# A change to a kernel

A Trainium2 kernel in raw Bass. Each change is traced through the code before it is run; then its result is given, and at the end why.

## The inputs

From the reference program:

~~~python
kernel_name = 'mk_flamingo_gated_d4_seqx_r8_94ecb7'
~~~

The reference program's inputs, by name, type and shape:

~~~text
x: float32 [64, 128, 128]
ctx_512: float32 [64, 77, 64]
g_xattn: float32 [4]
g_ffn: float32 [4]
L0_xattn_Wq: float32 [128, 128]
L0_xattn_Wkv: float32 [256, 64]
L0_xattn_Wo: float32 [128, 128]
L0_ffn_Wg: float32 [4, 128]
L0_ffn_bg: float32 [4]
L0_ffn_Wi: float32 [512, 128]
L0_ffn_Wo: float32 [128, 512]
L0_ffn_A: float32 [4, 4, 128]
L0_ffn_B: float32 [4, 512, 4]
L1_xattn_Wq: float32 [128, 1024]
L1_xattn_Wk: float32 [64, 1024]
L1_xattn_Wv: float32 [64, 1024]
L1_xattn_Wo: float32 [1024, 128]
L1_xattn_bo: float32 [128]
L1_ffn_Wg: float32 [128, 8]
L1_ffn_W1: float32 [8, 128, 512]
L1_ffn_W3: float32 [8, 128, 512]
L1_ffn_W2: float32 [8, 512, 128]
L2_xattn_Wq: float32 [128, 128]
L2_xattn_bq: float32 [128]
L2_xattn_Wk: float32 [64, 128]
L2_xattn_bk: float32 [128]
L2_xattn_Wv: float32 [64, 128]
L2_xattn_bv: float32 [128]
L2_xattn_Wo: float32 [128, 128]
L2_xattn_bo: float32 [128]
L2_ffn_gate_w: float32 [16, 128]
L2_ffn_w_gate: float32 [16, 128, 64]
L2_ffn_w_up: float32 [16, 128, 64]
L2_ffn_w_down: float32 [16, 64, 128]
L2_ffn_ws_gate: float32 [128, 64]
L2_ffn_ws_up: float32 [128, 64]
L2_ffn_ws_down: float32 [64, 128]
L3_xattn_ln1_g: float32 [128]
L3_xattn_ln1_b: float32 [128]
L3_xattn_ln2_g: float32 [128]
L3_xattn_ln2_b: float32 [128]
L3_xattn_a1_wq: float32 [16, 128, 32]
L3_xattn_a1_wk: float32 [16, 128, 32]
L3_xattn_a1_wv: float32 [16, 128, 32]
L3_xattn_a1_li1_w: float32 [512, 128]
L3_xattn_a1_li1_b: float32 [128]
L3_xattn_a1_lnx_g: float32 [128]
L3_xattn_a1_lnx_b: float32 [128]
L3_xattn_a1_lny_g: float32 [128]
L3_xattn_a1_lny_b: float32 [128]
L3_xattn_a1_ln3_g: float32 [128]
L3_xattn_a1_ln3_b: float32 [128]
L3_xattn_a1_li2_w: float32 [128, 512]
L3_xattn_a1_li2_b: float32 [512]
L3_xattn_a1_li3_w: float32 [512, 128]
L3_xattn_a1_li3_b: float32 [128]
L3_xattn_a2_wq: float32 [16, 128, 32]
L3_xattn_a2_wk: float32 [16, 64, 32]
L3_xattn_a2_wv: float32 [16, 64, 32]
L3_xattn_a2_li1_w: float32 [512, 128]
L3_xattn_a2_li1_b: float32 [128]
L3_xattn_a2_lnx_g: float32 [128]
L3_xattn_a2_lnx_b: float32 [128]
L3_xattn_a2_lny_g: float32 [64]
L3_xattn_a2_lny_b: float32 [64]
L3_xattn_a2_ln3_g: float32 [128]
L3_xattn_a2_ln3_b: float32 [128]
L3_xattn_a2_li2_w: float32 [128, 512]
L3_xattn_a2_li2_b: float32 [512]
L3_xattn_a2_li3_w: float32 [512, 128]
L3_xattn_a2_li3_b: float32 [128]
L3_ffn_cn_w1: float32 [128, 128]
L3_ffn_cn_b1: float32 [128]
L3_ffn_cn_w2: float32 [128, 64]
L3_ffn_cn_b2: float32 [64]
L3_ffn_cn_w3: float32 [64, 32]
L3_ffn_cn_b3: float32 [32]
L3_ffn_cn_w4: float32 [32, 1]
L3_ffn_cn_b4: float32 [1]
L3_ffn_gc_w1: float32 [128, 64]
L3_ffn_gc_b1: float32 [64]
L3_ffn_gc_w2: float32 [64, 32]
L3_ffn_gc_b2: float32 [32]
L3_ffn_gc_w3: float32 [32, 1]
L3_ffn_gc_b3: float32 [1]
L3_ffn_adaptive_range: float32 [1]
~~~

## The kernel

This version passes the check below. Parts that the changes do not touch are left out, as marked.

~~~python
from contextlib import ExitStack
import numpy as np
import concourse.bass as bass
from concourse import mybir
F32 = mybir.dt.float32
F16 = mybir.dt.float16
U32 = mybir.dt.uint32
ALU = mybir.AluOpType
ACT = mybir.ActivationFunctionType
AX = mybir.AxisListType.X
P = 128
HEADS = 16
KEYS = 77
CTX = 64
LN_EPS = 1e-5
BANK = 512
SPLIT = 64.0
SPLIT_EXP = 1024.0
AHEAD = 4
CHUNK = 4
class It:
    def __init__(self, b, half, par):
        self.b, self.half, self.par = b, half, par
def skewed(eng, n, steps, lead):
    lead = min(lead, n)
    last = max(lag for _, lag in steps)
    assert lead % 2 == 0 and n % 2 == 0 and (n == lead or lead >= last + 2)
    def peeled(ts):
        for t in ts:
            for step, lag in steps:
                if 0 <= t - lag < n:
                    step(It(t - lag, (t - lag) // 2, (t - lag) % 2))
    peeled(range(lead))
    if n > lead:
        with eng.Fori(lead // 2, n // 2) as pair:
            for u in range(2):
                for step, lag in steps:
                    step(It(pair * 2 + (u - lag), pair + (u - lag) // 2, (u - lag) % 2))
    peeled(range(n, n + last))
def first_of(it):
    return isinstance(it.b, int) and it.b == 0
def numbered(name, step, count, lag):
    return {f"{name}{c}": (lambda it, c=c: step(it, c), lag) for c in range(count)}
def later(steps, names):
    for name in names.split():
        steps[name] = (steps[name][0], steps[name][1] + 1)
def in_order(steps, names):
    assert sorted(steps) == sorted(names.split())
    return [steps[name] for name in names.split()]
def nth(it, per=1, c=None, ago=0, back=0):
    value = it.b * per + ((per - 1 if c is None else c) + 1 - back - ago * per)
    return None if isinstance(value, int) and value <= 0 else value
def loads(it, per=1):
    return (it.half + 1) * (16 * per)
class Stage:
    def __init__(self, nc, name):
        self.nc, self.name, self.sems, self.ctx = nc, name, [], ExitStack()
    def __enter__(self):
        return self
    def sb(self, name, shape, dtype=F32):
        return self.ctx.enter_context(self.nc.sbuf_tensor(f"{self.name}_{name}", list(shape), dtype))
    def sb2(self, name, shape, dtype=F32):
        return [self.sb(f"{name}{i}", shape, dtype) for i in range(2)]
    def ps(self, name):
        return self.ctx.enter_context(self.nc.psum_tensor(f"{self.name}_{name}", [P, BANK], F32))
    def sem(self, name):
        s = self.ctx.enter_context(self.nc.semaphore(f"{self.name}_{name}"))
        self.sems.append(s)
        return s
    def sem2(self, name):
        return [self.sem(f"{name}{i}") for i in range(2)]
# ... lines 72 to 80 left out
class LnFront:
    def __init__(self, st, g, ps_xT):
        self.g, self.ps_xT = g, ps_xT
        self.stats, self.mv = st.sb2("stats", [P, 6]), st.sb2("mv", [P, 2])
        self.ve, self.rstd = st.sb2("ve", [P, 1]), st.sb2("rstd", [P, 1])
        self.xn, self.xT = st.sb2("xn", [P, P]), st.sb2("xT", [P, P])
        self.s_mv, self.s_ve = st.sem("s_mv"), st.sem("s_ve")
        self.s_rstd, self.s_xn = st.sem("s_rstd"), st.sem("s_xn")
        self.s_turned, self.s_xT = st.sem("s_turned"), st.sem("s_xT")
# ... lines 90 to 111 left out
    def normalize(self, dve, it):
# ... lines 113 to 123 left out
        pe.transpose(self.ps_xT, self.xn[it.par][:, :], self.g.ident[:, :]).then_inc(self.s_turned, 1)
    def fetch(self, act, it, used, per=1):
        act.wait_ge(self.s_turned, nth(it))
        if (due := nth(it, per=per, ago=2)) is not None:
# ... lines 128 to 147 stand in the diff
    def view(self, c):
        n = self.first[c + 1] - self.first[c]
        return self.banks[c][:, 0:n * self.keys].rearrange("p (h t) -> p h t", t=self.keys)
    def maximum(self, dve, it, c):
# ... lines 152 to 156 left out
    def shift(self, dve, it, c):
        a, b = self.first[c], self.first[c + 1]
        dve.wait_ge(self.s_max, nth(it, self.nb, c))
        if (due := nth(it, self.nc_, ago=2)) is not None:
            dve.wait_ge(self.s_turn, due)
        dve.tensor_tensor(self.probs[it.par][:, a:b, :], self.view(c),
                          self.mx[it.par][:, a:b].unsqueeze(2).to_broadcast([P, b - a, self.keys]),
                          ALU.subtract).then_inc(self.s_shift, 1)
    def exponential(self, act, it, c):
# ... lines 166 to 168 left out
        act.activation(v, v, ACT.Exp, scale=self.scale).then_inc(self.s_exp, 1)
    def turn(self, pe, it, c, ready=None, ready_per=None):
        bank = max(k for k in range(self.nb) if self.first[k] < CHUNK * (c + 1))
        if ready is None:
# ... lines 173 to 179 stand in the diff
                                self.probs[it.par][:, CHUNK * c + k, :], self.g.ident[:, :])
# ... lines 181 to 190 stand in the diff
    def remainder(self, dve, it, c):
        dve.wait_ge(self.s_fetch, nth(it, self.nc_, c))
# ... lines 193 to 201 stand in the diff
            else:
                products = ((self.probsT, values_of(h)),)
            for i, (p, v) in enumerate(products):
                last = pe.matmul(out_of(h), p[c % 2][:, cols], v, start=(i == 0), stop=(i == len(products) - 1))
        last.then_inc(self.s_values, 1)
# ... lines 207 to 212 stand in the diff
        wq_s, wk_s, wv_s, wo_s = (st.sb("wq", [P, P]), st.sb("wk", [CTX, P]), st.sb("wv", [CTX, P]),
                                  st.sb("wo", [P, P]))
        bqkv_s, bo_s, bvo_s = st.sb("bqkv", [P, 3]), st.sb("bo", [P, P]), st.sb("bvo", [P, P])
        s_bvo, s_bias = st.sem("s_bvo"), st.sem("s_bias")
# ... lines 217 to 223 stand in the diff
        pa, po, py = st.ps("pa"), st.ps("po"), st.ps("py")
        q_p, k_p, v_p = pa[:, P:2 * P], pa[:, 2 * P:2 * P + KEYS], pa[0:KEYS, 3 * P:4 * P]
        v_heads = v_p.rearrange("p (h d) -> p h d", d=D)
# ... lines 227 to 234 stand in the diff
        weights = [(wq_s[:, :], wq), (wk_s[:, :], wk), (wv_s[:, :], wv), (wo_s[:, :], wo)]
        if biased:
            weights += [(bqkv_s[:, 0:1], bq), (bqkv_s[:, 1:2], bk), (bqkv_s[:, 2:3], bv),
                        (bo_s[:, :], bo.partition_broadcast(P))]
        all_weights = 16 * len(weights)
        with nc.Block() as block:
            @block.sync
            def _(sp):
                for dst, src in weights:
                    sp.dma_start(dst, src).then_inc(s_w, 16)
                def context(it):
                    if (due := nth(it, ago=2)) is not None:
                        sp.wait_ge(s_kv, due)
                    sp.dma_start(ctxT[it.par][:, :], g.ctxT_d[:, bass.ds(it.b, 1), :].rearrange("c b t -> c (b t)")).then_inc(s_ctx[it.par], 16)
                skewed(sp, g.B, [(context, 0)], 2)
            @block.gpsimd
            def _(pool):
# ... lines 252 to 257 stand in the diff
                        pool.wait_ge(sm.s_scores, due)
                    pool.tensor_tensor(keys[it.par][:, :, :],
                                       kT[it.par][:, :].unsqueeze(1).to_broadcast([P, HEADS, KEYS]),
                                       g.head8[:, :].unsqueeze(2).to_broadcast([P, HEADS, KEYS]),
                                       ALU.mult).then_inc(s_keys, 1)
# ... lines 263 to 270 left out
                skewed(pool, g.B, steps, 6)
            @block.tensor
            def _(pe):
# ... lines 274 to 277 left out
                def keys_values(it):
                    p = it.par
                    pe.wait_ge(s_ctx[it.par], loads(it))
# ... lines 281 to 291 left out
                def score(it, c):
# ... lines 293 to 295 left out
                    if (due := nth(it, 3, c, back=3)) is not None:
                        pe.wait_ge(sm.s_shift, due)
                    pe.matmul(scores[c][:, 0:(b - a) * KEYS], qT[it.par][:, :],
                              keys[it.par][:, a:b, :].rearrange("p h t -> p (h t)"),
                              start=True, stop=True).then_inc(sm.s_scores, 1)
                def weigh(it, c):
                    if c == 0:
# ... lines 303 to 310 stand in the diff
                        pe.wait_ge(s_x, due)
                    pe.transpose(oT_p, o_s[it.par][:, :], g.ident[:, :]).then_inc(s_oTp, 1)
                def output(it):
                    pe.wait_ge(s_oT, nth(it))
                    pe.matmul(y_p, oT[it.par][:, :], wo_s[:, :], start=True, stop=True).then_inc(s_y, 1)
                steps = {**numbered("turn_p", lambda it, c: sm.turn(pe, it, c), 4, 3), **numbered("score", score, 3, 2),
                         **numbered("weigh", weigh, 4, 3), "keys_values": (keys_values, 1), "queries": (queries, 1),
                         "turn_o": (turn_o, 4), "output": (output, 4)}
                skewed(pe, g.B, in_order(steps, "turn_p0 turn_p1 score0 turn_p2 score1 weigh0 turn_p3 weigh1 turn_o keys_values "
                                                "score2 output weigh2 weigh3 queries"), 6)
            @block.scalar
            def _(act):
                act.wait_ge(s_w, all_weights)
                def project(it):
# ... lines 325 to 328 left out
                        act.wait_ge(s_keys, due)
                    if biased:
                        act.activation(kT[p][:, :], k_p, ACT.Identity, bias=bqkv_s[:, 1:2]).then_inc(s_kT, 1)
                    else:
                        act.copy(kT[p][:, :], k_p).then_inc(s_kT, 1)
# ... lines 334 to 340 stand in the diff
                    if (due := nth(it, 3, ago=2)) is not None:
                        act.wait_ge(sm.s_scores, due)
                    if biased:
                        act.activation(qT[p][:, :], q_p, ACT.Identity, bias=bqkv_s[:, 0:1]).then_inc(s_qT, 1)
                    else:
                        act.copy(qT[p][:, :], q_p).then_inc(s_qT, 1)
                def fetch_o(it):
# ... lines 348 to 350 left out
                    act.copy(oT[it.par][:, :], oT_p).then_inc(s_oT, 1)
                steps = {**numbered("fetch_p", lambda it, c: sm.fetch(act, it, c), 4, 3),
                         **numbered("exp", lambda it, c: sm.exponential(act, it, c), 3, 2),
                         "fetch_o": (fetch_o, 4), "project": (project, 1), "fetch_values": (fetch_values, 1), "fetch_q": (fetch_q, 1)}
                later(steps, "exp2")
                skewed(act, g.B, in_order(steps, "fetch_p0 fetch_p1 exp2 fetch_p2 fetch_p3 fetch_o exp0 project fetch_values "
                                                 "exp1 fetch_q"), 6)
            @block.vector
            def _(dve):
# ... lines 360 to 365 left out
                def divide(it):
# ... lines 367 to 370 left out
                    dve.reciprocal(recip[p][:, :], o_p[:, :, D]).then_inc(s_recip, 1)
# ... lines 372 to 374 left out
                    dve.tensor_tensor(o_s[p][:, :].rearrange("p (h d) -> p h d", d=D), o_p[:, :, 0:D],
                                      recip[p][:, :].unsqueeze(2).to_broadcast([P, HEADS, D]),
                                      ALU.mult).then_inc(s_o, 1)
                def statistics(it):
                    if isinstance(it.b, int) and it.b == AHEAD:
                        dve.wait_ge(g.s_x_rest, 16)
# ... lines 381 to 387 stand in the diff
                    if biased:
                        dve.wait_ge(s_bo, nth(it))
                    dve.wait_ge(s_y, nth(it))
                    dve.wait_ge(ln.s_xn, nth(it))
                    dve.scalar_tensor_tensor(x, y_p, g.gates[:, gate:gate + 1], x, ALU.mult, ALU.add).then_inc(s_x, 1)
# ... lines 393 to 401 stand in the diff
    def __init__(self, st, g, ps_xT, split=True):
        self.g, self.ps_xT, self.split = g, ps_xT, split
        self.stats, self.mv = st.sb("stats", [P, GROUP, 6]), st.sb2("mv", [P, GROUP, 2])
        self.ve, self.rstd = st.sb2("ve", [P, GROUP]), st.sb2("rstd", [P, GROUP])
        self.xn, self.xT = st.sb2("xn", [P, GROUP * P]), st.sb2("xT", [P, GROUP * P])
        self.s_mv, self.s_ve, self.s_rstd = st.sem("s_mv"), st.sem("s_ve"), st.sem("s_rstd")
        self.s_xn, self.s_turned, self.s_xT = st.sem("s_xn"), st.sem("s_turned"), st.sem("s_xT")
        if split:
            self.xhi, self.xlo = st.sb2("xhi", [P, GROUP * P], F16), st.sb2("xlo", [P, GROUP * P], F16)
            self.s_hi, self.s_lo = st.sem("s_hi"), st.sem("s_lo")
# ... lines 412 to 433 left out
    def normalize(self, dve, it):
# ... lines 435 to 449 left out
    def fetch(self, act, it, used, per=1):
# ... lines 451 to 453 left out
        act.copy(self.xT[it.par][:, :], self.ps_xT[:, :]).then_inc(self.s_xT, 1)
        if self.split:
            act.wait_ge(self.s_xT, nth(it))
            act.activation(self.xhi[it.par][:, :], self.xT[it.par][:, :], ACT.Copy, scale=SPLIT).then_inc(self.s_hi, 1)
    def remainder(self, dve, it):
        dve.wait_ge(self.s_hi, nth(it))
        dve.scalar_tensor_tensor(self.xlo[it.par][:, :], self.xT[it.par][:, :], SPLIT, self.xhi[it.par][:, :],
                                 ALU.mult, ALU.subtract).then_inc(self.s_lo, 1)
class Router:
    def __init__(self, st, g, experts, front, ps, wg, bias=None):
        E = self.E = experts
        self.g, self.front, self.ps, self.wg, self.bias = g, front, ps, wg, bias
        self.logits, self.act_in = st.sb("logits", [P, GROUP, E]), st.sb("act_in", [P, GROUP, E])
        self.act_out, self.sel = st.sb("act_out", [P, GROUP, E]), st.sb("sel", [P, GROUP, E])
        self.same, self.above = st.sb("same", [P, GROUP, E, E]), st.sb("above", [P, GROUP, E, E])
        self.before = st.sb("before", [P, E, E])
        self.rank, self.one = st.sb("rank", [P, GROUP, E]), st.sb("one", [P, GROUP])
        self.w = st.sb2("route", [P, GROUP, E])
        self.s_before, self.s_logits, self.s_in, self.s_less, self.s_out, self.s_w = [
            st.sem(n) for n in ("s_before", "s_logits", "s_in", "s_less", "s_out", "s_route")]
# ... lines 474 to 488 left out
    def fetch(self, dve, it):
# ... lines 490 to 493 left out
        src = self.ps[:, 0:GROUP * E].rearrange("p (j e) -> p j e", e=E)
        if self.bias is None:
            last = dve.tensor_copy(self.logits[:, :, :], src)
        else:
            last = dve.tensor_tensor(self.logits[:, :, :], src,
# ... lines 499 to 542 left out
def l0_ffn(nc, g, a):
    E, R, F = 4, 4, 512
    FT = F // P
    n = g.B // GROUP
    with Stage(nc, "l0f") as st:
# ... lines 548 to 551 left out
        hi, lo = st.sb("hi", [P, E, F], F16), st.sb("lo", [P, E, F], F16)
# ... lines 553 to 559 left out
        s_w, s_low, s_we = st.sem("s_w"), st.sem("s_low"), st.sem("s_we")
# ... lines 561 to 564 left out
        with nc.Block() as block:
            @block.sync
            def _(sp):
                for dst, src in weights:
                    sp.dma_start(dst, src).then_inc(s_w, 16)
# ... lines 570 to 581 left out
            def _(pe):
# ... lines 583 to 585 left out
                def hidden(it, j, e):
# ... lines 587 to 589 left out
                    if (due := nth(it, 4 * GROUP, 4 * j + e, back=4)) is not None:
# ... lines 591 to 594 left out
                def turn(it, j):
                    pe.wait_ge(s_hs, nth(it, GROUP, j))
                    if (due := nth(it, GROUP, j, back=1)) is not None:
# ... lines 598 to 601 left out
                def down(it, j):
                    pe.wait_ge(s_hT, nth(it, GROUP, j))
                    if (due := nth(it, GROUP, j, back=1)) is not None:
# ... lines 605 to 609 left out
                steps = {**numbered("hidden", lambda it, c: hidden(it, c // E, c % E), GROUP * E, 2),
                         **numbered("turn", turn, GROUP, 2), **numbered("down", down, GROUP, 2),
                         "turn_x": (lambda it: fr.turn(pe, it), 1), "score": (lambda it: rt.score(pe, it), 1)}
                later(steps, "turn3 down2 down3")
                skewed(pe, n, in_order(steps, "hidden0 hidden1 hidden2 turn3 hidden3 down2 turn_x hidden4 hidden5 score turn0 "
# ... lines 615 to 617 left out
            def _(act):
                for e in range(E):
                    act.wait_ge(s_we, e + 1)
                    act.activation(hi[:, e, :], we[:, e, :], ACT.Copy, scale=SPLIT).then_inc(s_whi, 1)
                def relu_(it, j, e):
# ... lines 623 to 625 left out
                    if (due := nth(it, 3 * GROUP, 3 * j + 2, back=3)) is not None:
                        act.wait_ge(s_pair, due)
                    act.activation(relu[e][:, :], ps_h[e][:, :], ACT.Relu,
                                   scale=rt.w[it.par][:, j, e:e + 1]).then_inc(s_relu, 1)
                def fetch_hT(it, j):
                    act.wait_ge(s_hTp, nth(it, GROUP, j))
                    if (due := nth(it, GROUP, j, back=2)) is not None:
                        act.wait_ge(s_y, due)
                    act.copy(hT[j % 2][:, :], ps_hT[:, :]).then_inc(s_hT, 1)
                steps = {**numbered("relu", lambda it, c: relu_(it, c // E, c % E), GROUP * E, 2),
                         **numbered("fetch", fetch_hT, GROUP, 2), "fetch_x": (lambda it: fr.fetch(act, it, s_h, 4 * GROUP), 1),
                         "exp": (lambda it: rt.function(act, it, ACT.Exp), 1)}
                later(steps, "fetch3")
                skewed(act, n, in_order(steps, "relu0 relu1 relu2 relu3 fetch3 fetch_x relu4 relu5 relu6 relu7 fetch0 relu8 relu9 "
                                               "relu10 relu11 fetch1 exp relu12 relu13 relu14 relu15 fetch2"), 6)
            @block.vector
            def _(dve):
# ... lines 643 to 646 left out
                for e in range(E):
                    dve.wait_ge(s_whi, e + 1)
                    dve.scalar_tensor_tensor(lo[:, e, :], we[:, e, :], SPLIT, hi[:, e, :], ALU.mult, ALU.subtract).then_inc(s_wlo, 1)
                dve.wait_ge(rt.s_before, 2)
                def scores(it):
                    dve.wait_ge(rt.s_out, nth(it))
                    rt.reciprocal_of_sum(dve, rt.act_out, times=SPLIT ** -2)
# ... lines 654 to 671 left out
                def total(it, j):
                    dve.wait_ge(s_pair, nth(it, 3 * GROUP, 3 * j + 1))
                    if (due := nth(it, GROUP, j, back=2)) is not None:
# ... lines 675 to 678 left out
                steps = {**numbered("pair", lambda it, c: pair(it, c // 2, c % 2), 2 * GROUP, 2), **numbered("total", total, GROUP, 2),
                         **numbered("add", add, GROUP, 2), "normalize": (lambda it: fr.normalize(dve, it), 1),
                         "statistics": (lambda it: fr.statistics(dve, it), 0), "remainder": (lambda it: fr.remainder(dve, it), 1),
                         "logits": (lambda it: rt.fetch(dve, it), 1), "less_maximum": (lambda it: rt.less_maximum(dve, it), 1),
                         "scores": (scores, 1), "choose": (choose, 1)}
                later(steps, "add2 add3")
                steps = in_order(steps, "normalize pair0 pair1 total0 add2 statistics pair2 pair3 total1 remainder add3 logits "
                                        "pair4 less_maximum pair5 total2 scores add0 pair6 pair7 total3 choose add1")
                skewed(dve, n, steps, 6)
TILE = 512
def l1_rows(g):
    tokens = g.B * P
    return 8 * tokens + 8 * TILE
def l1_ffn(nc, g, a):
    E, F = 8, 512
    FT = F // P
    n = g.B // GROUP
    tokens = g.B * P
    TILES = 2 * tokens // TILE + E
    CHOICES = 2 * GROUP
    with Stage(nc, "l1f") as st:
        wg, w13, w2 = st.sb("wg", [P, E]), st.sb2("w13", [P, 2, F]), st.sb("w2", [P, E, FT * P])
        split = st.sb("split", [P, E, 2, 2 * F], F16)
        parts, down_w = st.sb2("parts", [P, 2, 2 * F], F16), st.sb2("down", [P, FT * P])
# ... lines 703 to 710 left out
def route_tokens(nc, g, a, outer, n, E, F, TILES, wg, w13, w2, split, slots, route, table, s_g, s_w13, s_w2, s_whi, s_wlo):
# ... lines 712 to 715 left out
    with Stage(nc, "l1r") as st:
# ... lines 717 to 731 left out
        with nc.Block() as block:
# ... lines 733 to 794 left out
            def _(act):
                def round_weights(e):
                    act.wait_ge(s_w13[e], 32)
                    act.activation(split[:, e, 0, :], w13[e % 2][:, :, :].rearrange("p i f -> p (i f)"), ACT.Copy,
                                   scale=SPLIT).then_inc(s_whi, 1)
                def fetch(it):
# ... lines 801 to 803 left out
                    act.copy(fr.xT[it.par][:, :], ps_xT[:, :]).then_inc(fr.s_xT, 1)
# ... lines 805 to 811 left out
            def _(dve):
                dve.wait_ge(rt.s_before, 2)
                def split_weights(e):
                    dve.wait_ge(s_whi, e + 1)
                    dve.scalar_tensor_tensor(split[:, e, 1, :], w13[e % 2][:, :, :].rearrange("p i f -> p (i f)"), SPLIT,
                                             split[:, e, 0, :], ALU.mult, ALU.subtract).then_inc(s_wlo, 1)
                def normalize(it):
# ... lines 819 to 911 left out
def run_experts(nc, g, outer, E, F, TILES, w2, split, parts, down_w, table):
    FT = F // P
    W = TILE
    xs = g.xs
    with Stage(nc, "l1e") as st:
# ... lines 917 to 922 left out
        s_x, s_parts, s_down_w, s_out = st.sem2("s_x"), st.sem2("s_parts"), st.sem2("s_down_w"), st.sem2("s_out")
        s_turned, s_hi, s_lo, s_up, s_silu, s_gated, s_y, s_fetched = [
            st.sem(k) for k in ("s_turned", "s_hi", "s_lo", "s_up", "s_silu", "s_gated", "s_y", "s_fetched")]
        with nc.Block() as block:
            @block.sync
            def _(sp):
                rows = {}
                def load(it):
# ... lines 931 to 940 left out
                    sp.dma_start(parts[p][:, :, :], split[:, bass.ds(e, 1), :, :].rearrange("p o k f -> p (o k) f")).then_inc(s_parts[p], 16)
# ... lines 942 to 990 left out
            def _(act):
                def high(it):
# ... lines 993 to 996 left out
                    act.activation(xhi[p][:, :], ps_xT[:, :], ACT.Copy, scale=SPLIT).then_inc(s_hi, 1)
                def silu_(it, t):
# ... lines 999 to 1001 left out
                    act.activation(silu[t % 2][:, :], ps_1[t % 2][:, :], ACT.Silu, scale=SPLIT ** -2).then_inc(s_silu, 1)
                def fetch(it):
# ... lines 1004 to 1007 left out
                    act.copy(y_out[p][:, :], ps_y[p][:, :]).then_inc(s_fetched, 1)
# ... lines 1009 to 1012 left out
            def _(dve):
                def low(it):
                    p = it.par
                    dve.wait_ge(s_hi, nth(it))
                    dve.scalar_tensor_tensor(xlo[p][:, :], ps_xT[:, :], SPLIT, xhi[p][:, :], ALU.mult, ALU.subtract).then_inc(s_lo, 1)
# ... lines 1018 to 1058 left out
def l2_ffn(nc, g, a):
# ... lines 1060 to 1064 left out
    with Stage(nc, "l2f") as st:
# ... lines 1066 to 1076 left out
        s_w, s_pass = st.sem("s_w"), st.sem("s_pass")
# ... lines 1078 to 1083 left out
        with nc.Block() as block:
            @block.sync
            def _(sp):
                for dst, src in weights:
                    sp.dma_start(dst, src).then_inc(s_w, 16)
# ... lines 1089 to 1160 left out
            def _(act):
                def fetch_x(it):
                    fr.fetch(act, it, s_up, K)
                    if first_of(it):
                        act.wait_ge(s_w, 16 * len(weights))
                        for (hi, lo), routed, shared in ((parts[0], gate_w, sg), (parts[1], up_w, su)):
                            act.activation(hi[:, 0:E * M], routed[:, :], ACT.Copy, scale=SPLIT).then_inc(s_whi, 1)
                            act.activation(hi[:, E * M:], shared[:, :], ACT.Copy, scale=SPLIT).then_inc(s_whi, 1)
                def silu_(it, k):
# ... lines 1170 to 1173 left out
                    act.activation(silu[k % 2][:, 0:w], ps_g[k % 2][:, 0:w], ACT.Silu,
                                   scale=SPLIT ** -2).then_inc(s_silu, 1)
                def fetch_hT(it, k):
# ... lines 1177 to 1179 left out
                    if k % CH == 2:
                        act.copy(hT[k % 2][0:M, 0:P], ps_hT[0:M, 0:P]).then_inc(s_hT, 1)
                    else:
                        act.copy(hT[k % 2][:, :], ps_hT[:, :]).then_inc(s_hT, 1)
# ... lines 1184 to 1191 left out
            def _(dve):
                def remainder(it):
                    if first_of(it):
                        n_parts = 0
                        for (hi, lo), routed, shared in ((parts[0], gate_w, sg), (parts[1], up_w, su)):
                            for cols, w in ((slice(0, E * M), routed), (slice(E * M, E * M + M), shared)):
                                n_parts += 1
                                dve.wait_ge(s_whi, n_parts)
                                dve.scalar_tensor_tensor(lo[:, cols], w[:, :], SPLIT, hi[:, cols],
                                                         ALU.mult, ALU.subtract).then_inc(s_wlo, 1)
                    fr.remainder(dve, it)
# ... lines 1203 to 1237 left out
def l1_xattn(nc, g, a):
    D = 64
    PAIRS = HEADS // 2
    HELD = [6, 6, 4]
    W = CTX + 1
    scale = float(D) ** -0.5
    with Stage(nc, "l1x") as st:
# ... lines 1245 to 1253 left out
        scores = [st.ps(f"scores{i}") for i in range(3)]
        turned = [st.ps(f"turned{i}") for i in range(2)]
        pa, po, py = st.ps("pa"), st.ps("po"), st.ps("py")
        o_p = po[:, 0:CHUNK * W].rearrange("p (h e) -> p h e", e=W)
        y_p = py[:, 0:P]
        ln = LnFront(st, g, pa[:, 0:P])
        sm = Softmax(st, g, scores, HELD, KEYS, scale, turned, split=True)
        s_w, s_ctx, s_set = st.sem("s_w"), st.sem2("s_ctx"), st.sem("s_set")
# ... lines 1262 to 1266 left out
        with nc.Block() as block:
            @block.sync
            def _(sp):
                for dst, src in weights:
                    sp.dma_start(dst, src).then_inc(s_w, 16)
                sp.wait_ge(s_set, 4)
                def context(it):
# ... lines 1274 to 1279 left out
                    sp.dma_start(pair_ctx[p][0:CTX, 0:KEYS], one).then_inc(s_ctx[p], 16)
                    sp.dma_start(pair_ctx[p][CTX:P, KEYS:2 * KEYS], one).then_inc(s_ctx[p], 16)
                    sp.dma_start(ctx1[p][:, 0:CTX], g.ctx_d[:, bass.ds(it.b, 1), :].rearrange("t b c -> t (b c)")).then_inc(s_ctx[p], 16)
# ... lines 1283 to 1295 left out
            def _(pe):
                pe.wait_ge(s_w, 16 * len(weights))
                banks = [scores[0], scores[1], turned[0], turned[1]]
# ... lines 1299 to 1323 left out
                def score(it, c):
                    pe.wait_ge(s_ctx[it.par], loads(it, 3))
# ... lines 1326 to 1363 left out
            def _(act):
                for i, (bank, dst) in enumerate([(scores[0], qk[:, 0:BANK]), (scores[1], qk[:, BANK:2 * BANK]),
# ... lines 1366 to 1368 left out
                    act.copy(dst, bank[:, :]).then_inc(s_fused, 1)
                def round_context(it):
                    act.wait_ge(s_ctx[it.par], loads(it, 3))
                    if (due := nth(it, 4, ago=2)) is not None:
                        act.wait_ge(sm.s_values, due)
                    act.activation(ctx_hi[it.par][:, :], ctx1[it.par][:, :], ACT.Copy, scale=SPLIT).then_inc(s_chi, 1)
                def fetch_q(it, c):
# ... lines 1376 to 1378 left out
                    act.copy(qT[it.par][:, 4 * c:4 * c + 4, :].rearrange("p i t -> p (i t)"), pa[:, :]).then_inc(s_qT, 1)
                def fetch_o(it, c):
# ... lines 1381 to 1383 left out
                    act.copy(oT[it.par][:, 4 * c:4 * c + 4, :].rearrange("p i t -> p (i t)"), py[:, :]).then_inc(s_oT, 1)
# ... lines 1385 to 1391 left out
            def _(dve):
                dve.wait_ge(s_w, 16 * len(weights))
                dve.tensor_scalar(bo[:, :], bo[:, :], g.gates[:, 1:2], None, ALU.mult).then_inc(s_gated_bo, 1)
                def divide(it, c):
# ... lines 1396 to 1399 left out
                    dve.reciprocal(recip[p][:, 4 * c:4 * c + 4], o_p[:, :, CTX]).then_inc(s_recip, 1)
# ... lines 1401 to 1424 left out
class Norm:
    def __init__(self, st, g, name, rows, width):
        self.g, self.rows, self.width = g, rows, width
        self.stats, self.mv = st.sb(f"{name}_st", [rows, 6]), st.sb2(f"{name}_mv", [rows, 2])
        self.ve, self.rstd = st.sb2(f"{name}_ve", [rows, 1]), st.sb2(f"{name}_rs", [rows, 1])
        self.s_mv, self.s_ve, self.s_rstd, self.s_hat, self.s_pass = [
            st.sem(f"{name}_{k}") for k in ("s_mv", "s_ve", "s_rstd", "s_hat", "s_pass")]
# ... lines 1432 to 1451 left out
    def hat(self, dve, it, src, dst):
        p = it.par
        dve.wait_ge(self.s_rstd, nth(it))
        dve.tensor_scalar(dst, src, self.mv[p][:, 0:1], self.rstd[p][:, 0:1], ALU.subtract, ALU.mult).then_inc(self.s_hat, 1)
def l3_attention(nc, g, a, name, pre, first):
    D = 32
    G4 = P // D
    J = HEADS // G4
    T = P if first else KEYS
    C = P if first else CTX
    scale = float(D) ** -0.5
    with Stage(nc, name) as st:
# ... lines 1464 to 1470 left out
        keys = st.sb2("keys", [P, J, G4, T])
        if not first:
            vhi, vlo = st.sb2("vhi", [T, HEADS * D], F16), st.sb2("vlo", [T, HEADS * D], F16)
            s_vhi, s_vlo = st.sem("s_vhi"), st.sem("s_vlo")
# ... lines 1475 to 1477 left out
        scores = [st.ps(f"scores{i}") for i in range(4)]
        turned = [st.ps(f"turned{i}") for i in range(2)]
        pa, po = st.ps("pa"), st.ps("po")
        sm = Softmax(st, g, scores, [4] * 4, T, scale, turned, split=not first)
# ... lines 1482 to 1487 left out
        s_w, s_ctx, s_mask, s_x1 = st.sem("s_w"), st.sem2("s_ctx"), st.sem("s_later"), st.sem("s_x1")
# ... lines 1489 to 1501 left out
        with nc.Block() as block:
            @block.sync
            def _(sp):
                for dst, src in weights:
                    sp.dma_start(dst, src).then_inc(s_w, 16)
                if not first:
                    def context(it):
                        if (due := nth(it, ago=2)) is not None:
                            sp.wait_ge(ny.s_hat, due)
                        sp.dma_start(ctx_in[it.par][:, :], g.ctx_d[:, bass.ds(it.b, 1), :].rearrange("t b c -> t (b c)")).then_inc(s_ctx[it.par], 16)
# ... lines 1512 to 1546 left out
            def _(pe):
# ... lines 1548 to 1581 left out
                def weigh(it, c):
# ... lines 1583 to 1586 left out
                    def values_of(h):
                        cols = slice(h * D, (h + 1) * D)
                        return vals[it.par][:, cols] if first else (vhi[it.par][:, cols], vlo[it.par][:, cols])
# ... lines 1590 to 1611 left out
            def _(act):
                act.wait_ge(s_w, all_weights)
                def fetch_x(it):
# ... lines 1615 to 1621 left out
                    src = pa[:, 0:P] if first else pa[0:CTX, P:P + KEYS]
                    act.activation(yT[p][:, :], src, ACT.Identity, bias=col[0:C, 3:4], scale=col[0:C, 2:3]).then_inc(s_xT, 1)
                def fetch_q(it):
# ... lines 1625 to 1627 left out
                    act.copy(qT[it.par][:, :, :].rearrange("p j t -> p (j t)"), pa[:, :]).then_inc(s_qT, 1)
                def fetch_k(it):
# ... lines 1630 to 1632 left out
                    act.copy(kT[it.par][:, :, :].rearrange("p j t -> p (j t)"), pa[:, 0:J * T]).then_inc(s_kT, 1)
                def fetch_v(it):
# ... lines 1635 to 1637 left out
                    if first:
                        act.copy(vals[it.par][:, :], pa[0:T, :]).then_inc(s_vals, 1)
                    else:
                        act.activation(vhi[it.par][:, :], pa[0:T, :], ACT.Copy, scale=SPLIT).then_inc(s_vhi, 1)
                def fetch_o(it):
# ... lines 1643 to 1645 left out
                    act.activation(oT[it.par][:, :, :].rearrange("p j t -> p (j t)"), po[:, :], ACT.Copy,
                                   scale=1.0 if first else 1.0 / (SPLIT * SPLIT_EXP)).then_inc(s_oT, 1)
# ... lines 1648 to 1656 left out
            def _(dve):
# ... lines 1658 to 1676 left out
                def stats_z(it):
                    n3.statistics(dve, it, z(it))
                    dve.wait_ge(s_ctx[it.par], loads(it))
# ... lines 1680 to 1686 left out
                def value_remainder(it):
                    dve.wait_ge(s_vhi, nth(it))
# ... lines 1689 to 1696 left out
                def divide(it):
# ... lines 1698 to 1706 left out
                    dve.tensor_tensor(o_s[p][:, :].rearrange("p (h d) -> p h d", d=D), po[:, :].rearrange("p (h d) -> p h d", d=D),
                                      recip[p][:, :].unsqueeze(2).to_broadcast([P, HEADS, D]), ALU.mult).then_inc(s_o, 1)
# ... lines 1709 to 1728 left out
class GroupNorm:
    def __init__(self, st, g, name):
        self.g, self.stats, self.mv = g, st.sb(f"{name}_st", [P, GROUP, 6]), st.sb2(f"{name}_mv", [P, GROUP, 2])
        self.ve, self.rstd = st.sb2(f"{name}_ve", [P, GROUP]), st.sb2(f"{name}_rs", [P, GROUP])
        self.s_mv, self.s_ve, self.s_rstd, self.s_hat, self.s_pass = [
            st.sem(f"{name}_{k}") for k in ("s_mv", "s_ve", "s_rstd", "s_hat", "s_pass")]
# ... lines 1735 to 1762 left out
def l3_mlp(nc, g, a, name, pre, first):
    F = 4 * P
    FT = F // P
    W = GROUP * P
    n = g.B // GROUP
    with Stage(nc, name) as st:
# ... lines 1769 to 1777 left out
        s_w, s_turn, s_yT, s_h, s_hT, s_y, s_a1, s_a2, s_sum, s_m, s_done = [
            st.sem(k) for k in ("s_w", "s_turn", "s_yT", "s_h", "s_hT", "s_y", "s_a1", "s_a2", "s_sum", "s_m", "s_done")]
# ... lines 1780 to 1791 left out
        with nc.Block() as block:
            @block.sync
            def _(sp):
                for dst, src in weights:
                    sp.dma_start(dst, src).then_inc(s_w, 16)
# ... lines 1797 to 1847 left out
            def _(act):
                act.wait_ge(s_w, all_weights)
                def fetch(it):
# ... lines 1851 to 1853 left out
                    act.activation(yT[it.par][:, :], ps_t[:, :], ACT.Identity, bias=col[:, 1:2], scale=col[:, 0:1]).then_inc(s_yT, 1)
# ... lines 1855 to 1895 left out
def l3_ffn(nc, g, a):
# ... lines 1897 to 1900 left out
    W = GROUP * P
    with Stage(nc, "l3f") as st:
# ... lines 1903 to 1921 left out
        s_w, s_const, s_const2 = st.sem("s_w"), st.sem("s_const"), st.sem("s_const2")
# ... lines 1923 to 1936 left out
        with nc.Block() as block:
            @block.sync
            def _(sp):
                for dst, src in weights:
                    sp.dma_start(dst, src).then_inc(s_w, 16)
# ... lines 1942 to 1952 left out
            def _(pe):
# ... lines 1954 to 1980 left out
                def layer1(it, k):
# ... lines 1982 to 1987 left out
                    src = fr.xT[it.par] if k == 0 else uT[k]
                    pe.matmul(ps_b[k][:, :], w1[:, :], src[:, :], start=True, stop=True).then_inc(s_h1p[k], 1)
# ... lines 1990 to 2013 left out
            def _(act):
                def fetch(it, k):
# ... lines 2016 to 2018 left out
                    act.copy(uT[k][:, :], ps_a[k][:, :]).then_inc(s_uT[k], 1)
# ... lines 2020 to 2034 left out
                def tanh(it, k):
# ... lines 2036 to 2038 left out
                    act.activation(th[k][:, :], ps_a[k][:, 0:GROUP], ACT.Tanh, bias=half[:, 0:1], scale=0.5).then_inc(s_th[k], 1)
                def fetch_mean(it):
                    act.wait_ge(s_meanp, nth(it))
                    act.copy(mean[:, :], ps_g[:, 0:GROUP]).then_inc(s_mean, 1)
# ... lines 2043 to 2051 left out
                def global3(it):
# ... lines 2053 to 2055 left out
                    act.activation(gth[:, :], ps_g[:, 0:GROUP], ACT.Tanh, bias=half[:, 1:2], scale=0.5).then_inc(s_gth, 1)
# ... lines 2057 to 2066 left out
            def _(dve):
# ... lines 2068 to 2079 left out
                def couple(it, k):
# ... lines 2081 to 2086 left out
                    src = u[k][it.par][:, :].rearrange("p (j d) -> p j d", d=P)
# ... lines 2088 to 2090 left out
                    dve.tensor_tensor(t, src, cp[k][:, :].unsqueeze(2).to_broadcast([P, GROUP, P]), ALU.mult).then_inc(s_tw[k], 1)
# ... lines 2092 to 2109 left out
                def normalize(it):
# ... lines 2111 to 2124 left out
    g.B = a["x"].shape[1]
    g.ctxT_d, g.ctx_d = a["ctxT"], a["ctx"]
    with ExitStack() as ctx:
        def sb(name, shape):
            return ctx.enter_context(nc.sbuf_tensor(name, shape, F32))
# ... lines 2130 to 2240 left out
~~~

## The check

Each version is built for the chip and then run in the instruction-level simulator with its race detector on. The run must end, and the outputs must be finite and agree with the reference within bounds. A version can fail by a data race, a semaphore race, a deadlock, NaN or inf, wrong values, a read of memory that it has not written, or a refusal by the build. The simulator fills memory that was never written with NaN and refuses most reads of bytes that still belong to an earlier tile. The race detector takes semaphore waits and drains, with what follows from them, as order. Queue order serves between TensorE's matmuls and transposes, except in the row-tile case below; on another engine it does not order a compute instruction's write after an earlier compute instruction's read, whatever the distance. It also counts as data races, when nothing orders them, two engines on one PSUM bank and 32-partition quadrant, reads included; two matmuls from different row tiles of one tiling mode into one bank and quadrant; and two Pool instructions in which different Q7 cores both read or both write the same 16 partitions, the cores being counted from each operand's start partition. A wait on an engine's compute instruction covers its earlier compute instructions. Most reads of SBUF or PSUM bytes last written under another tensor's name are refused, padding included.

## Change 1, to the kernel above

~~~diff
--- before.py
+++ after.py
@@ -128,20 +128,23 @@
             act.wait_ge(used, due)
         act.copy(self.xT[it.par][:, :], self.ps_xT).then_inc(self.s_xT, 1)
 class Softmax:
-    def __init__(self, st, g, banks, heads_of_bank, keys, scale, ps_turn, split=False):
+    def __init__(self, st, g, banks, heads_of_bank, keys, scale, ps_turn, split=False, last_whole=False):
         self.g, self.banks, self.keys, self.scale = g, banks, keys, scale
         self.nb, self.first = len(heads_of_bank), [0]
         for n in heads_of_bank:
             self.first.append(self.first[-1] + n)
         self.ps_turn = ps_turn
         self.mx, self.probs = st.sb2("mx", [P, HEADS]), st.sb2("probs", [P, HEADS, keys])
-        self.split = split
+        self.split, self.last_whole = split, last_whole
+        if last_whole:
+            self.wholeT = st.sb("wholeT", [keys, CHUNK * P])
         if split:
             self.hiT, self.loT = st.sb2("hiT", [keys, CHUNK * P], F16), st.sb2("loT", [keys, CHUNK * P], F16)
             self.s_rest = st.sem("s_rest")
         else:
             self.probsT = st.sb2("probsT", [keys, CHUNK * P])
         self.nc_ = HEADS // CHUNK
+        self.rests = self.nc_ - 1 if last_whole else self.nc_
         self.s_scores, self.s_max, self.s_shift, self.s_exp = (
             st.sem("s_scores"), st.sem("s_max"), st.sem("s_shift"), st.sem("s_exp"))
         self.s_turn, self.s_fetch, self.s_values = st.sem("s_turnp"), st.sem("s_fetchp"), st.sem("s_values")
@@ -173,7 +176,13 @@
             pe.wait_ge(self.s_exp, nth(it, self.nb, bank))
         else:
             pe.wait_ge(ready, nth(it, ready_per, c))
-        if (due := nth(it, self.nc_, c, back=2)) is not None:
+        if self.last_whole:
+            if c == 1:
+                if (due := nth(it, self.nc_, self.nc_ - 1, ago=1)) is not None:
+                    pe.wait_ge(self.s_fetch, due)
+            elif (due := nth(it, self.rests, c - 2 if c >= 2 else self.rests - 1, ago=0 if c >= 2 else 1)) is not None:
+                pe.wait_ge(self.s_rest, due)
+        elif (due := nth(it, self.nc_, c, back=2)) is not None:
             pe.wait_ge(self.s_rest if self.split else self.s_fetch, due)
         for k in range(CHUNK):
             last = pe.transpose(self.ps_turn[c % 2][0:self.keys, k * P:(k + 1) * P],
@@ -181,10 +190,12 @@
         last.then_inc(self.s_turn, 1)
     def fetch(self, act, it, c):
         act.wait_ge(self.s_turn, nth(it, self.nc_, c))
-        if (due := nth(it, self.nc_, c, back=2)) is not None:
+        if (due := nth(it, self.nc_, c, back=4 if self.last_whole and c % 2 else 2)) is not None:
             act.wait_ge(self.s_values, due)
         src = self.ps_turn[c % 2][0:self.keys, :]
-        if self.split:
+        if self.last_whole and c == self.nc_ - 1:
+            act.copy(self.wholeT[:, :], src).then_inc(self.s_fetch, 1)
+        elif self.split:
             act.activation(self.hiT[c % 2][:, :], src, ACT.Copy, scale=SPLIT_EXP).then_inc(self.s_fetch, 1)
         else:
             act.copy(self.probsT[c % 2][:, :], src).then_inc(self.s_fetch, 1)
@@ -193,9 +204,16 @@
         dve.scalar_tensor_tensor(self.loT[c % 2][:, :], self.ps_turn[c % 2][0:self.keys, :], SPLIT_EXP,
                                  self.hiT[c % 2][:, :], ALU.mult, ALU.subtract).then_inc(self.s_rest, 1)
     def times_values(self, pe, it, c, out_of, values_of):
-        pe.wait_ge(self.s_rest if self.split else self.s_fetch, nth(it, self.nc_, c))
+        whole = self.last_whole and c == self.nc_ - 1
+        if self.split and not whole:
+            pe.wait_ge(self.s_rest, nth(it, self.rests, c))
+        else:
+            pe.wait_ge(self.s_fetch, nth(it, self.nc_, c))
         for k in range(CHUNK):
             h, cols = CHUNK * c + k, slice(k * P, (k + 1) * P)
+            if whole:
+                last = pe.matmul(out_of(h), self.wholeT[:, cols], values_of(h), start=True, stop=True)
+                continue
             if self.split:
                 vhi, vlo = values_of(h)
                 products = ((self.hiT, vhi), (self.hiT, vlo), (self.loT, vhi))
@@ -207,6 +225,7 @@
 def small_head_attention(nc, g, name, wq, wk, wv, wo, bq=None, bk=None, bv=None, bo=None, gate=0):
     D = P // HEADS
     HELD = [6, 6, 4]
+    SPLITS = HEADS - CHUNK
     scale = float(D) ** -0.5
     biased = bq is not None
     with Stage(nc, name) as st:
@@ -217,7 +236,8 @@
         ctxT = st.sb2("ctxT", [CTX, KEYS])
         qT, kT = st.sb2("qT", [P, P]), st.sb2("kT", [P, KEYS])
         keys = st.sb2("keys", [P, HEADS, KEYS])
-        vhi, vlo = st.sb2("vhi", [KEYS, HEADS, D + 1], F16), st.sb2("vlo", [KEYS, HEADS, D + 1], F16)
+        vhi, vlo = st.sb2("vhi", [KEYS, SPLITS, D + 1], F16), st.sb2("vlo", [KEYS, SPLITS, D + 1], F16)
+        vwhole = st.sb2("vwhole", [KEYS, CHUNK, D + 1])
         recip, o_s, oT = st.sb2("recip", [P, HEADS]), st.sb2("o", [P, P]), st.sb2("oT", [P, P])
         scores = [st.ps(f"scores{i}") for i in range(3)]
         turned = [st.ps(f"turned{i}") for i in range(2)]
@@ -227,8 +247,8 @@
         o_p = po[:, 0:HEADS * (D + 1)].rearrange("p (h e) -> p h e", e=D + 1)
         oT_p, y_p = py[:, 0:P], py[:, P:2 * P]
         ln = LnFront(st, g, pa[:, 0:P])
-        sm = Softmax(st, g, scores, HELD, KEYS, scale, turned, split=True)
-        s_w, s_ctx, s_ones = st.sem("s_w"), st.sem2("s_ctx"), st.sem("s_ones")
+        sm = Softmax(st, g, scores, HELD, KEYS, scale, turned, split=True, last_whole=True)
+        s_w, s_ctx, s_ones, s_vwhole = st.sem("s_w"), st.sem2("s_ctx"), st.sem("s_ones"), st.sem("s_vwhole")
         s_kv, s_q, s_kT, s_vhi, s_vlo, s_qT, s_keys = [st.sem(n) for n in ("s_kv", "s_q", "s_kT", "s_vhi", "s_vlo", "s_qT", "s_keys")]
         s_recip, s_o, s_oTp, s_oT, s_y, s_x, s_bo = [
             st.sem(n) for n in ("s_recip", "s_o", "s_oTp", "s_oT", "s_y", "s_x", "s_bo")]
@@ -252,6 +272,7 @@
                 for i in range(2):
                     pool.memset(vhi[i][:, :, D:D + 1], SPLIT).then_inc(s_ones, 1)
                     pool.memset(vlo[i][:, :, D:D + 1], 0.0).then_inc(s_ones, 1)
+                    pool.memset(vwhole[i][:, :, D:D + 1], 1.0).then_inc(s_ones, 1)
                 def spread(it):
                     pool.wait_ge(s_kT, nth(it))
                     if (due := nth(it, 3, ago=2)) is not None:
@@ -303,8 +324,12 @@
                         pe.wait_ge(s_vlo, nth(it))
                         if (due := nth(it, ago=1)) is not None:
                             pe.wait_ge(s_o, due)
-                        pe.wait_ge(s_ones, 4)
-                    sm.times_values(pe, it, c, lambda h: o_p[:, h, :], lambda h: (vhi[it.par][:, h, :], vlo[it.par][:, h, :]))
+                        pe.wait_ge(s_ones, 6)
+                    if c == 3:
+                        pe.wait_ge(s_vwhole, nth(it))
+                        sm.times_values(pe, it, c, lambda h: o_p[:, h, :], lambda h: vwhole[it.par][:, h - SPLITS, :])
+                    else:
+                        sm.times_values(pe, it, c, lambda h: o_p[:, h, :], lambda h: (vhi[it.par][:, h, :], vlo[it.par][:, h, :]))
                 def turn_o(it):
                     pe.wait_ge(s_o, nth(it))
                     if (due := nth(it, ago=1)) is not None:
@@ -334,7 +359,8 @@
                 def fetch_values(it):
                     if (due := nth(it, 4, ago=2)) is not None:
                         act.wait_ge(sm.s_values, due)
-                    act.activation(vhi[it.par][:, :, 0:D], v_heads, ACT.Copy, scale=SPLIT).then_inc(s_vhi, 1)
+                    act.activation(vhi[it.par][:, :, 0:D], v_heads[:, 0:SPLITS, :], ACT.Copy, scale=SPLIT).then_inc(s_vhi, 1)
+                    act.copy(vwhole[it.par][:, :, 0:D], v_heads[:, SPLITS:HEADS, :]).then_inc(s_vwhole, 1)
                 def fetch_q(it):
                     p = it.par
                     act.wait_ge(s_q, nth(it))
@@ -381,7 +407,7 @@
                     ln.statistics(dve, it)
                 def value_remainder(it):
                     dve.wait_ge(s_vhi, nth(it))
-                    dve.scalar_tensor_tensor(vlo[it.par][:, :, 0:D], v_heads, SPLIT, vhi[it.par][:, :, 0:D],
+                    dve.scalar_tensor_tensor(vlo[it.par][:, :, 0:D], v_heads[:, 0:SPLITS, :], SPLIT, vhi[it.par][:, :, 0:D],
                                              ALU.mult, ALU.subtract).then_inc(s_vlo, 1)
                 def add(it):
                     x = g.x[:, bass.ts(it.b, P)]
@@ -393,9 +419,9 @@
                 steps = {**numbered("maximum", lambda it, c: sm.maximum(dve, it, c), 3, 2),
                          **numbered("shift", lambda it, c: sm.shift(dve, it, c), 3, 2),
                          "statistics": (statistics, 0), "normalize": (lambda it: ln.normalize(dve, it), 1),
-                         **numbered("remainder", lambda it, c: sm.remainder(dve, it, c), 4, 3),
+                         **numbered("remainder", lambda it, c: sm.remainder(dve, it, c), 3, 3),
                          "values": (value_remainder, 1), "divide": (divide, 4), "add": (add, 4)}
-                skewed(dve, g.B, in_order(steps, "divide remainder0 remainder1 maximum0 normalize maximum1 shift0 remainder2 remainder3 "
+                skewed(dve, g.B, in_order(steps, "divide remainder0 remainder1 maximum0 normalize maximum1 shift0 remainder2 "
                                                  "shift1 statistics values maximum2 add shift2"), 6)
 GROUP = 4
 class GroupFront:
~~~

### Trace

1. Hunks in order.
 - `Softmax.__init__`: a `last_whole` flag, a single `wholeT` of [77, 512] F32, and `rests` = 3 (4 without the flag).
 - `turn`: new waits before writing `ps_turn[c % 2]`, on `s_fetch` for c = 1 and on `s_rest` otherwise.
 - `fetch`: `back=4` for odd c; c = 3 copies to `wholeT`.
 - `times_values`: c = 3 waits on `s_fetch` and does one F32 matmul per head; the others wait on `s_rest` at 3 per item.
 - `small_head_attention`: `vhi`/`vlo` shrink to 12 heads; `vwhole` [77, 4, 9] F32 twice; semaphore `s_vwhole`.
 - Pool: `vwhole` ones column set to 1.0; `s_ones` reaches 6.
 - PE `weigh`: waits for `s_ones` 6, and at c = 3 for `s_vwhole`.
 - ACT `fetch_values`: 12 heads to `vhi`, plus a second instruction copying 4 heads from bank `pa` to `vwhole`.
 - DVE `value_remainder`: 12 heads. `remainder` is numbered 0 to 2.

2. Do the other `Softmax` users change? With `last_whole=False`, `rests` is `nc_` = 4, `turn` falls to the old `elif`, `back` is 2, and `times_values` waits on `s_rest` or `s_fetch` at 4 per item. These values equal the old ones.

3. Are the `ps_turn` banks free when `turn` writes them? Take item b.
 - c = 0: `nth(it, 3, 2, ago=1)` = 3b, so remainder2 of item b-1 is done. That was the last reader of `turned[0]`, and it waited on its fetch.
 - c = 1: `nth(it, 4, 3, ago=1)` = 4b, so fetch3 of item b-1 is done, the last reader of `turned[1]`; remainder1 of b-1 was waited for by turn 3 of b-1.
 - c = 2: 3b+1, remainder0 of item b. c = 3: 3b+2, remainder1 of item b.
 For b = 0 the waits at c = 0 and c = 1 give 0 and are skipped as `None`. For b = 5 the four are 15, 20, 16, 17. Bank reuse is ordered.

4. Are the SBUF halves free when `fetch` writes them? `s_values` rises 4 per item.
 - c = 0: 4b-1, weigh2 of b-1, last reader of `hiT[0]`.
 - c = 1: back 4 gives 4b-2, weigh1 of b-1, last reader of `hiT[1]`.
 - c = 2: 4b+1, weigh0 of b.
 - c = 3: 4b, weigh3 of b-1, last reader of the single `wholeT`.
 `loT[c % 2]` is written by `remainder` after `dve.wait_ge(self.s_fetch, nth(it, self.nc_, c))`, and so inherits the same order. All four counts fit.

5. Could the new counts deadlock? `s_rest` now rises by 3 per item from remainder0..2, and `times_values` asks 3b+c+1 for c = 0..2. weigh3 asks `s_fetch` 4b+4, from fetch3. On PE, turn_p3 stands before weigh1 and waits for remainder1, which needs fetch1 and turn1. For c = 3, fetch3 waits on weigh3 of the previous item, issued in the previous trip. `s_vwhole` is asked at b+1; that copy was issued two trips earlier on ACT (lag 1 against 3). No cycle appears in the printed lines.

6. Are the values right with mixed scales? Heads 0..11 accumulate 64·1024·(p·v), and their ones column gives 64·1024·sum(p). Heads 12..15 accumulate p·v with ones 1.0. `divide` uses each head's own column, `dve.reciprocal(recip[p][:, :], o_p[:, :, D])`, then multiplies per head, so scale cancels for each. Index `h - SPLITS` runs 0..3 for h = 12..15. Each head's group opens with `start` and closes before the next opens, so clearing bits over bank `po` harms no open sum. F32 operands on 77 rows with 9 columns are ordinary.

7. Who writes `vwhole` before weigh3 reads it? Columns 0..7 come from the ACT copy, awaited through `s_vwhole`; column 8 from the Pool memset, awaited through `s_ones` 6 (three memsets for each of 2 buffers). Reuse: ACT waits `nth(it, 4, ago=2)` = 4b-4, all weighs of b-2. The wait stands ahead of both ACT instructions. Size: `wholeT` adds 2048 bytes, `vwhole` 288, and the `vhi`/`vlo` shrink gives back 288; growth is small.

8. What does the added ACT instruction do in bank `pa`? `v_p = pa[0:KEYS, 3 * P:4 * P]`, and `v_heads` is a view of it, so `v_heads[:, SPLITS:HEADS, :]` is read at partitions 0..76 (quadrants 0 to 2) of bank `pa`. The ACT order is:
 - `act.activation(vhi..., v_heads[:, 0:SPLITS, :], ...).then_inc(s_vhi, 1)`
 - `act.copy(vwhole..., v_heads[:, SPLITS:HEADS, :]).then_inc(s_vwhole, 1)`

 DVE reads the same bank in `value_remainder`, after only `dve.wait_ge(s_vhi, nth(it))`. For b = 0, `s_vhi` becomes 1 when the first activation completes. At that moment DVE may read heads 0..11 while ACT starts reading heads 12..15. The columns differ, but bank and quadrants are the same.

9. Does anything else order this pair? Before the change, ACT's read of `v_heads` ended with the increment that DVE awaited, so the two reads never overlapped. Now the copy lies behind that increment. For DVE first, then ACT: ACT has no wait between its two instructions. For ACT first, then DVE: an earlier DVE wait would have to cover the copy. In trip t, DVE passes divide, remainders, maximum0, normalize, maximum1, shift0, shift1 and statistics before `values`; those concern attention of items t-2 and older, or the layer norm of t-1 and t. The copy belongs to item t-1, after `project` on ACT. In the printed code only `weigh` at c = 3 awaits `s_vwhole`, two trips later. So the pair is unordered in every trip. The Trainium skill's PSUM page states that ScalarE and VectorE reading one bank and quadrant together collide, even on disjoint columns; the race check counts reads too.

10. The next PE writes to `pa` (transpose, `queries`) have their waits in omitted lines; whether any covers the copy cannot be told, and nothing rests on it.

11. Weighing: buffer reuse, counts and scaling hold. The unordered ACT and DVE reads of bank `pa` first occur at item 0's value fetch, long before any output, and recur for every item. On the likely timing both start right after `s_vhi` rises. The forecast is a data race in the form of a PSUM bank conflict between `act.copy(vwhole...)` and `value_remainder`.

Verdict before the run: it fails with a data race (chance of passing: 4 in 100).

### Result

The version failed with a data race.

~~~text
PsumBankConflict: PSUM bank conflict (core 0): DVE READ(l0x_pa) and the earlier Activation READ(l0x_pa) both use PSUM bank 5, partitions 0-31, and nothing orders them: the earlier instruction is Activation instruction #5 and engine DVE is only synchronized with Activation instructions through #4.
Prior Instruction I-1106 : ACT TensorCopy out=[dt.float32@l0x_vwhole0_set:[[36, 77], [9, 4], [1, 8]]] in=[dt.float32@l0x_pa_set+480:[[512, 77], [1, 32]]]  update:S[l0x_s_vwhole]++1
Current Instruction I-1445 : DVE TensorScalarPtr wait:S[l0x_s_vhi]>=1 out=[dt.float16@l0x_vlo0_set:[[108, 77], [9, 12], [1, 8]]] in=[dt.float32@l0x_pa_set+384:[[512, 77], [1, 96]], 64, dt.float16@l0x_vhi0_set:[[108, 77], [9, 12], [1, 8]]] op0=AluOpType.mult reverse0=False op1=AluOpType.subtract reverse1=False apply_transpose=False is_tensor_scalar_addr=False is_scalar_tensor_tensor=True is_tensor_tensor_scan=False negate_second_output=False  update:S[l0x_s_vlo]++1
~~~

## Trying a fix

Steps 8 and 9 found it: the prior I-1106 (Activation #5) copies to `vwhole`; the current I-1445 on DVE awaits only `s_vhi`>=1, thus #4, both reading bank 5. Copying before the `s_vhi` increment orders the pair, also for any left-out wait on `s_vhi` or `s_vlo`.

~~~diff
--- before.py
+++ after.py
@@ -360,6 +360,6 @@
                     if (due := nth(it, 4, ago=2)) is not None:
                         act.wait_ge(sm.s_values, due)
+                    act.copy(vwhole[it.par][:, :, 0:D], v_heads[:, SPLITS:HEADS, :]).then_inc(s_vwhole, 1)
                     act.activation(vhi[it.par][:, :, 0:D], v_heads[:, 0:SPLITS, :], ACT.Copy, scale=SPLIT).then_inc(s_vhi, 1)
-                    act.copy(vwhole[it.par][:, :, 0:D], v_heads[:, SPLITS:HEADS, :]).then_inc(s_vwhole, 1)
                 def fetch_q(it):
                     p = it.par
~~~

A wait on `s_vhi` now covers the copy as an earlier ACT instruction, so `value_remainder` reads bank `pa` after both ACT reads. Counts and space stay the same, and the `s_values` wait still precedes both writes. A left-out PE wait on `s_vhi` or `s_vlo` likely guards the next write to `pa` and then covers the copy too. The remaining risk is a second fault in the new softmax counts, though steps 3 to 5 hold. Chance of passing: 91 in 100.

The patched version passed the check.

The pass confirms that the swap orders the two reads of `pa`, and that no second fault is left in the patched version in the simulator; the patched version was not run on a chip. The patch cures the fault and keeps the change. A wait on `s_vwhole` in `value_remainder` would also order the pair. What the tries call likely about PE waits is a guess at left-out lines.

## Why change 1 failed

The deciding rule is in the check as described: two engines on one PSUM bank and quadrant must be ordered, reads included. In the kernel before the change, one activation read all of `v_heads` and raised `s_vhi`, so the wait in `value_remainder` covered the whole read.

A chip would be harmed when the reads overlap: the Trainium skill's PSUM page measures ScalarE-read with VectorE-read on one bank and quadrant, disjoint columns included, as `PSUM_COLLISION`; colliding readers mostly get wrong data, less of it for smaller footprints. This kernel on a chip: not run.

The trace in hindsight. The forecast was right, and by the reported cause: steps 8 and 9 decide the case, and both hold. The recounts agree: waits 15, 20, 16, 17 at b = 5; `s_values` waits 4b-1, 4b-2, 4b+1, 4b; 288 bytes gained against 288 given back. Step 9's "unordered in every trip" rests partly on left-out lines of `normalize`, `statistics`, `maximum` and `divide`; the message shows item 0 only. Step 10 left open whether later PE writes to `pa` are ordered after the copy; the patched version, whose copy precedes the `s_vhi` increment, was accepted, so in it they are. For the failing version the point stays open. That pass also settles, for the simulator, the doubts about bank reuse, deadlock, scaling and first writes in steps 3 to 7, whose lines the patch leaves as they were, save the order of the two ACT instructions.

To carry over. When one PSUM read is split into two instructions on an engine, check that every other engine's access to that bank and quadrant is ordered before or after each of the two, even if all of them only read and the columns are disjoint.
